# A change to a kernel

A Trainium2 kernel in raw Bass. Each change is traced through the code before it is run; then its result is given, and at the end why.

## The inputs

From the reference program:

~~~python
kernel_name = 'mk_seq_postln_d1_jaxref_r8_4c2d12'
_drawn_inputs = setup_inputs
def setup_inputs(seed: int=0):
    np.random.seed(seed)
    _w = jnp.asarray
    def _L0_attn_setup():
        import jax, jax.numpy as jnp
        import numpy as np
        HEADS = 4
        DIM_HEAD = 32
        EPS = 1e-05
        key = jax.random.key(seed)
        ks = jax.random.split(key, 6)
        b, n, dim = (8, 512, 128)
        hidden = HEADS * DIM_HEAD
        x = jax.random.normal(ks[0], (b, n, dim), dtype=jnp.float32)
        gamma = jnp.ones((1, 1, dim), dtype=jnp.float32)
        beta = jnp.zeros((1, 1, dim), dtype=jnp.float32)
        w_qkv = jax.random.normal(ks[1], (dim, hidden * 3), dtype=jnp.float32) / np.sqrt(dim)
        w_out = jax.random.normal(ks[2], (hidden, dim), dtype=jnp.float32) / np.sqrt(hidden)
        b_out = jnp.zeros((dim,), dtype=jnp.float32)
        return {'x': x, 'gamma': gamma, 'beta': beta, 'w_qkv': w_qkv, 'w_out': w_out, 'b_out': b_out}
    _L0_attn_in = _L0_attn_setup()
    def _L0_ffn_setup():
        import jax, jax.numpy as jnp
        import numpy as np
        B, S, D, H, E, K = (2, 256, 128, 256, 8, 2)
        key = jax.random.key(seed)
        ks = jax.random.split(key, 9)
        sc_d = 1.0 / np.sqrt(D)
        sc_h = 1.0 / np.sqrt(H)
        return {'x': jax.random.normal(ks[0], (B, S, D), dtype=jnp.float32), 'w_router': jax.random.normal(ks[1], (E, D), dtype=jnp.float32) * sc_d, 'Wg': jax.random.normal(ks[2], (E, H, D), dtype=jnp.float32) * sc_d, 'Wu': jax.random.normal(ks[3], (E, H, D), dtype=jnp.float32) * sc_d, 'Wd': jax.random.normal(ks[4], (E, D, H), dtype=jnp.float32) * sc_h, 'sg': jax.random.normal(ks[5], (H, D), dtype=jnp.float32) * sc_d, 'su': jax.random.normal(ks[6], (H, D), dtype=jnp.float32) * sc_d, 'sd': jax.random.normal(ks[7], (D, H), dtype=jnp.float32) * sc_h}
    _L0_ffn_in = _L0_ffn_setup()
    _d = {'L0_attn_x': _L0_attn_in['x'], 'L0_attn_gamma': _L0_attn_in['gamma'], 'L0_attn_beta': _L0_attn_in['beta'], 'L0_attn_w_qkv': _L0_attn_in['w_qkv'], 'L0_attn_w_out': _L0_attn_in['w_out'], 'L0_attn_b_out': _L0_attn_in['b_out'], 'L0_ffn_w_router': _L0_ffn_in['w_router'], 'L0_ffn_Wg': _L0_ffn_in['Wg'], 'L0_ffn_Wu': _L0_ffn_in['Wu'], 'L0_ffn_Wd': _L0_ffn_in['Wd'], 'L0_ffn_sg': _L0_ffn_in['sg'], 'L0_ffn_su': _L0_ffn_in['su'], 'L0_ffn_sd': _L0_ffn_in['sd']}
    _x0 = _d['L0_attn_x']
    _d['L0_attn_x'] = jax.random.normal(jax.random.fold_in(jax.random.key(seed), 1), (8, 512, 128), dtype=_x0.dtype)
    del _x0
    return _d
def setup_inputs(seed=0):
    import zlib
    import numpy as np
    out = dict(_drawn_inputs(seed))
    spreads = {'L0_attn_gamma': (1.0, 0.2), 'L0_attn_beta': (0.0, 0.1), 'L0_attn_b_out': (0.0, 0.1)}
    factors = {}
    for name, (base, spread) in spreads.items():
        noise = np.random.default_rng([zlib.crc32(name.encode()), seed]).standard_normal(out[name].shape)
        drawn = base * np.exp(spread * noise) if base else spread * noise
        out[name] = jnp.asarray(drawn.astype(out[name].dtype))
    for name, factor in factors.items():
        out[name] = (out[name] * factor).astype(out[name].dtype)
    return out
~~~

## The kernel

This version passes the check below.

~~~python
import concourse.bass as bass
from concourse import mybir
from contextlib import ExitStack
class Tile:
    def __init__(self, t, parity):
        self.t, self.p = t, parity
    def next(self):
        return Tile(self.t + 1, 1 - self.p)
    def prev(self):
        return Tile(self.t - 1, 1 - self.p)
def build(nc, x_d, small_d, bout_d, experts_d, out_d):
    F32, F32R, U32 = mybir.dt.float32, mybir.dt.float32r, mybir.dt.uint32
    ALU = mybir.AluOpType
    ACT = mybir.ActivationFunctionType
    AX = mybir.AxisListType
    B, N, D = x_d.shape
    P = 128
    C = N // P
    NX = experts_d.shape[0]
    E = NX - 1
    H = (experts_d.shape[2]) // 3
    HH = H // P
    NH = NX * HH
    NG = E * HH
    HEADS, DH = 4, 32
    EPS = 1e-5
    LAST = B - 1
    R = 3
    LAG = 3
    WD = 2 * H
    ctx = ExitStack()
    with ctx:
        def sb(name, shape, dt=F32):
            return ctx.enter_context(nc.sbuf_tensor(name, shape, dt))
        def sem(name):
            return ctx.enter_context(nc.semaphore(name))
        w_raw = sb("w_raw", [P, NX, 3 * H])
        w_hi = sb("w_hi", [P, NX, 3 * H], F32R)
        w_lo = sb("w_lo", [P, NX, 3 * H], F32R)
        small = sb("small", [P, 4 * P + E + 2])
        wk, wv, wout, wqT = (small[:, i * P:(i + 1) * P] for i in range(4))
        router_raw = small[:, 4 * P:4 * P + E]
        gamma = small[:, 4 * P + E:4 * P + E + 1]
        beta = small[:, 4 * P + E + 1:4 * P + E + 2]
        router_hi = sb("router_hi", [P, E], F32R)
        router_lo = sb("router_lo", [P, E], F32R)
        bout = sb("bout", [P, D])
        ident = sb("ident", [P, P])
        head_mask = sb("head_mask", [P, P])
        iota = sb("iota", [P, E], U32)
        neg_half = sb("neg_half", [P, C])
        euler = sb("euler", [P, C])
        x_all = sb("x_all", [P, B, C, D])
        stats_all = sb("stats_all", [P, B, C, 6])
        mv_all = sb("mv_all", [P, B, C, 2])
        vareps_all = sb("vareps_all", [P, B, C])
        rstd_all = sb("rstd_all", [P, B, C])
        xhat = sb("xhat", [P, C, D])
        xnT = sb("xnT", [P, N])
        expT = sb("expT", [P, N])
        kneg = sb("kneg", [P, 1])
        ksum = sb("ksum", [P, 1])
        kinv = sb("kinv", [P, 1])
        probT = sb("probT", [P, N])
        prob = sb("prob", [P, C, P])
        av = sb("av", [P, P])
        ctxm = sb("ctxm", [P, P])
        ctxo = sb("ctxo", [P, D])
        mix = sb("mix", [P, D])
        x_plus = sb("x_plus", [P, C, D])
        x_twice = sb("x_twice", [P, C, D])
        res = sb("res", [P, C, D])
        stats = sb("stats", [P, C, 6])
        mv = sb("mv", [P, C, 2])
        vareps = sb("vareps", [P, C])
        rstd = sb("rstd", [P, C])
        x1 = [sb(f"x1_{i}", [P, C, D]) for i in range(2)]
        x1_hi = [sb(f"x1_hi{i}", [P, N], F32R) for i in range(2)]
        x1_lo = [sb(f"x1_lo{i}", [P, N], F32R) for i in range(2)]
        logits = sb("logits", [P, C, E])
        top = sb("top", [P, C, 8])
        topi = sb("topi", [P, C, 8], U32)
        gap = sb("gap", [P, C])
        gap_exp = sb("gap_exp", [P, C])
        den = sb("den", [P, C])
        weights = sb("weights", [P, C, 2])
        chosen = sb("chosen", [P, C, 2, E])
        chosen_w = sb("chosen_w", [P, C, 2, E])
        comb = sb("comb", [P, C, E])
        combT = sb("combT", [E, N])
        gate = sb("gate", [P, E, N])
        act_g = [sb(f"act_g{i}", [P, N]) for i in range(R)]
        hid = [sb(f"hid{i}", [P, N]) for i in range(R)]
        gated = [sb(f"gated{i}", [P, N]) for i in range(R)]
        h_hi = [sb(f"h_hi{i}", [P, N], F32R) for i in range(R)]
        h_lo = [sb(f"h_lo{i}", [P, N], F32R) for i in range(R)]
        yT = sb("yT", [P, N])
        res2 = sb("res2", [P, C, D])
        stats2 = sb("stats2", [P, C, 6])
        mv2 = sb("mv2", [P, C, 2])
        vareps2 = sb("vareps2", [P, C])
        rstd2 = sb("rstd2", [P, C])
        out_sb = sb("out_sb", [P, C, D])
        def bank(name):
            return ctx.enter_context(nc.psum_tensor(name, [P, N], F32))
        ps_g = [bank(f"ps_g{i}") for i in range(R)]
        ps_u = [bank(f"ps_u{i}") for i in range(R)]
        ps_y = bank("ps_y")
        ps_a = bank("ps_a")
        comb_dram = nc.dram_tensor("comb_dram", [B, E, N], F32, kind="Internal").ap()
        x_loaded = [sem(f"x_loaded{b}") for b in range(B)]
        small_loaded, bout_loaded = sem("small_loaded"), sem("bout_loaded")
        w_loaded = [sem(f"w_loaded{i}") for i in range(NX)]
        w_hi_done, w_lo_dve, w_lo_pool = sem("w_hi_done"), sem("w_lo_dve"), sem("w_lo_pool")
        router_hi_done, router_lo_done = sem("router_hi_done"), sem("router_lo_done")
        ident_zero, consts_done, mask_done = sem("ident_zero"), sem("consts_done"), sem("mask_done")
        mask_zero = sem("mask_zero")
        stats_all_done, mv_all_done = sem("stats_all_done"), sem("mv_all_done")
        vareps_all_done, rstd_all_done = sem("vareps_all_done"), sem("rstd_all_done")
        xhat_done, xhatT_done, xn_done = sem("xhat_done"), sem("xhatT_done"), sem("xn_done")
        k_done, kmax_done, exp_done = sem("k_done"), sem("kmax_done"), sem("exp_done")
        kinv_done, probT_done, probt_done = sem("kinv_done"), sem("probT_done"), sem("probt_done")
        prob_done, av_done, av_copied = sem("prob_done"), sem("av_done"), sem("av_copied")
        ctx_done, ctxm_done = sem("ctx_done"), sem("ctxm_done")
        ctxo_done, ctxo_copied = sem("ctxo_done"), sem("ctxo_copied")
        mix_done, mix_copied, attn_done = sem("mix_done"), sem("mix_copied"), sem("attn_done")
        x_plus_done, x_twice_done, res_done = sem("x_plus_done"), sem("x_twice_done"), sem("res_done")
        stats_done, mv_done = sem("stats_done"), sem("mv_done")
        vareps_done, rstd_done, x1_done = sem("vareps_done"), sem("rstd_done"), sem("x1_done")
        x1T_done, x1_hi_done, x1_lo_done = sem("x1T_done"), sem("x1_hi_done"), sem("x1_lo_done")
        logits_done, logits_copied = sem("logits_done"), sem("logits_copied")
        top_done, gap_done, gap_exp_done = sem("top_done"), sem("gap_done"), sem("gap_exp_done")
        den_done, w0_done, weights_done = sem("den_done"), sem("w0_done"), sem("weights_done")
        topi_done, chosen_done, chosen_w_done = sem("topi_done"), sem("chosen_done"), sem("chosen_w_done")
        comb_done, combT_done, combT_copied = sem("comb_done"), sem("combT_done"), sem("combT_copied")
        comb_stored = sem("comb_stored")
        gate_loaded = [sem(f"gate_loaded{e}") for e in range(E)]
        g_done, u_done, silu_done = sem("g_done"), sem("u_done"), sem("silu_done")
        hid_done, gated_done = sem("hid_done"), sem("gated_done")
        h_hi_done, h_lo_done, down_done = sem("h_hi_done"), sem("h_lo_done"), sem("down_done")
        y_copied, y_turned, res2_done = sem("y_copied"), sem("y_turned"), sem("res2_done")
        stats2_done, mv2_done = sem("stats2_done"), sem("mv2_done")
        vareps2_done, rstd2_done = sem("vareps2_done"), sem("rstd2_done")
        out_ready, out_stored = sem("out_ready"), sem("out_stored")
        class Slots:
            XT, K, EXP, PROB, AV, CTX, CTXO, MIX, ATT = 0, 1, 2, 5, 6, 7, 8, 9, 10
            NORM1, X1T, ROUTE, GAP, COMB = 11, 13, 14, 15, 17
            Y, NORM2 = 4, 5
        class FirstSlots(Slots):
            XT, K, EXP, PROB, AV, CTX, CTXO, MIX, ATT = 3, 4, 5, 6, 7, 8, 9, 10, 11
            NORM1, X1T, ROUTE, GAP, COMB = 12, 14, 15, 16, 17
        DVE_SPLITS = 6
        def bcast(ap, shape):
            return ap.to_broadcast(shape)
        waited = {e: sem(f"waited_{n}") for e, n in ((nc.vector, "dve"), (nc.gpsimd, "pool"), (nc.sync, "sp"))}
        def wait_apart(eng, semaphore, value):
            eng.wait_ge(semaphore, value)
            if not isinstance(value, int):
                eng.sem_inc(waited[eng], 1)
        block = ctx.enter_context(nc.Block())
        def steps(eng, step):
            step(Tile(0, 0), True, False)
            with eng.Fori(0, (B - 2) // 2) as i:
                step(Tile(i * 2 + 1, 1), False, False)
                step(Tile(i * 2 + 2, 0), False, False)
            step(Tile(LAST, LAST % 2), False, True)
        @block.sync
        def _(sp):
            x_view = x_d.rearrange("b (c p) d -> b p c d", p=P)
            def load_x(b):
                sp.dma_start(x_all[:, b, :, :], x_view[b]).then_inc(x_loaded[b], 16)
            def load_expert(e):
                sp.dma_start(w_raw[:, e, :], experts_d[e]).then_inc(w_loaded[e], 16)
            load_x(0)
            sp.dma_start(small[:, :], small_d).then_inc(small_loaded, 16)
            load_expert(0)
            sp.dma_start(bout[:, :], bout_d.partition_broadcast(P)).then_inc(bout_loaded, 16)
            load_x(1)
            for e in range(1, NX):
                load_expert(e)
            for b in range(2, B):
                load_x(b)
            def spread_gates(a):
                wait_apart(sp, combT_copied, a.t + 1)
                sp.dma_start(comb_dram[a.t], combT[:, :]).then_inc(comb_stored, 16)
                wait_apart(sp, comb_stored, a.t * 16 + 16)
                for e in range(E):
                    if not (isinstance(a.t, int) and a.t == 0):
                        sp.wait_ge(gated_done, (a.t - 1) * NG + HH * (e + 1))
                    sp.dma_start(gate[:, e, :], comb_dram[a.t, e].partition_broadcast(P))\
                      .then_inc(gate_loaded[e], 16)
            def store(t):
                wait_apart(sp, out_ready, t.t + 1)
                sp.dma_start(out_d.rearrange("b (c p) d -> b p c d", p=P)[t.t], out_sb[:, :, :])\
                  .then_inc(out_stored, 16)
            def step(t, first, last):
                if first:
                    spread_gates(t)
                else:
                    store(t.prev())
                if not last:
                    spread_gates(t.next())
            steps(sp, step)
            store(Tile(LAST, 0))
            sp.wait_ge(out_stored, 16 * B)
        @block.gpsimd
        def _(pool):
            pool.memset(ident[:, :], 0.0).then_inc(ident_zero, 1)
            pool.memset(neg_half[:, :], -0.5)
            pool.memset(euler[:, :], 2.718281828459045)
            pool.iota(iota[:, :], pattern=[[1, E]], base=0, channel_multiplier=0)
            pool.wait_ge(ident_zero, 1)
            pool.affine_select(out=ident[:, :], in_=ident[:, :], compare_op=ALU.not_equal, fill=1.0,
                               base=0, pattern=[[-1, P]], channel_multiplier=1).then_inc(consts_done, 1)
            pool.wait_ge(consts_done, 1)
            def inverse_root(out, var, tmp, var_ready, n, tmp_done, done):
                wait_apart(pool, var_ready, n)
                pool.tensor_scalar(tmp, var, EPS, None, ALU.add).then_inc(tmp_done, 1)
                pool.wait_ge(tmp_done, n)
                pool.tensor_tensor(out, tmp, neg_half[:, :], ALU.pow).then_inc(done, 1)
            def twice_x(a):
                if isinstance(a.t, int) and a.t < 2:
                    pool.wait_ge(x_loaded[a.t], 16)
                    pool.wait_ge(bout_loaded, 16)
                if not (isinstance(a.t, int) and a.t == 0):
                    wait_apart(pool, res_done, a.t)
                pool.tensor_tensor(x_plus[:, :, :], x_all[:, a.t, :, :],
                                   bout[:, None, :].to_broadcast([P, C, D]), ALU.add).then_inc(x_plus_done, 1)
                wait_apart(pool, x_plus_done, a.t + 1)
                pool.tensor_tensor(x_twice[:, :, :], x_plus[:, :, :], x_all[:, a.t, :, :], ALU.add)\
                    .then_inc(x_twice_done, 1)
            def norm_x(b):
                inverse_root(rstd_all[:, b, :], mv_all[:, b, :, 1], vareps_all[:, b, :],
                             mv_all_done, b + 1, vareps_all_done, rstd_all_done)
            def split_weights(e):
                pool.wait_ge(w_hi_done, e + 1)
                pool.tensor_tensor(w_lo[:, e, :], w_raw[:, e, :], w_hi[:, e, :].bitcast(F32), ALU.subtract)\
                    .then_inc(w_lo_pool, 1)
            def norm1(a):
                inverse_root(rstd[:, :], mv[:, :, 1], vareps[:, :], mv_done, a.t + 1, vareps_done, rstd_done)
            def gap_power(a):
                pool.wait_ge(gap_done, a.t + 1)
                pool.tensor_tensor(gap_exp[:, :], euler[:, :], gap[:, :], ALU.pow).then_inc(gap_exp_done, 1)
            def norm2(t):
                inverse_root(rstd2[:, :], mv2[:, :, 1], vareps2[:, :], mv2_done, t.t + 1, vareps2_done, rstd2_done)
            norm_x(0)
            twice_x(Tile(0, 0))
            norm_x(1)
            for e in range(DVE_SPLITS, NX):
                split_weights(e)
            norm1(Tile(0, 0))
            def gate_half(t, j):
                e = j // HH - 1
                n = t.t * NH + j
                if j % HH == 0:
                    pool.wait_ge(gate_loaded[e], t.t * 16 + 16)
                pool.wait_ge(hid_done, n + 1)
                if not (isinstance(n, int) and n < R):
                    pool.wait_ge(h_lo_done, n - R + 1)
                pool.tensor_tensor(gated[j % R][:, :], hid[j % R][:, :], gate[:, e, :], ALU.mult)\
                    .then_inc(gated_done, 1)
            def step(t, first, last):
                a = None if last else t.next()
                S = FirstSlots if first else Slots
                for j in range(NH):
                    if j >= HH:
                        gate_half(t, j)
                    if first:
                        if j == 0:
                            gap_power(t)
                        if j >= 3 and j % 2 and j // 2 + 1 < B:
                            norm_x(j // 2 + 1)
                    if not last:
                        if j == 1:
                            twice_x(a)
                        if j == S.NORM1:
                            norm1(a)
                        if j == S.GAP:
                            gap_power(a)
                    if not first and j == S.NORM2:
                        norm2(t.prev())
            steps(pool, step)
            norm2(Tile(LAST, 0))
        @block.scalar
        def _(act):
            act.wait_ge(small_loaded, 16)
            act.activation(router_hi[:, :], router_raw, ACT.Copy).then_inc(router_hi_done, 1)
            def split_weights(e):
                act.wait_ge(w_loaded[e], 16)
                act.activation(w_hi[:, e, :], w_raw[:, e, :], ACT.Copy).then_inc(w_hi_done, 1)
            def norm_out(a):
                act.wait_ge(xhatT_done, a.t + 1)
                act.activation(xnT[:, :], ps_a[:, :], ACT.Identity, bias=beta, scale=gamma)\
                   .then_inc(xn_done, 1)
            def exps(a):
                act.wait_ge(kmax_done, a.t + 1)
                act.activation(expT[:, :], ps_a[:, :], ACT.Exp, bias=kneg[:, :], accum_out=ksum[:, :])\
                   .then_inc(exp_done, 1)
            def copy(a, dst, src, ready, done):
                act.wait_ge(ready, a.t + 1)
                act.activation(dst, src, ACT.Copy).then_inc(done, 1)
            def copy_prob(a):
                copy(a, prob[:, :, :].rearrange("p c d -> p (c d)"), ps_a[:, :], probt_done, prob_done)
            def copy_ctxo(a):
                copy(a, ctxo[:, :], ps_a[:, 0:D], ctxo_done, ctxo_copied)
            def copy_mix(a):
                copy(a, mix[:, :], ps_a[:, 0:D], mix_done, mix_copied)
            def x1_high(a):
                copy(a, x1_hi[a.p][:, :], ps_a[:, :], x1T_done, x1_hi_done)
            def copy_combT(a):
                if not (isinstance(a.t, int) and a.t == 0):
                    act.wait_ge(comb_stored, a.t * 16)
                copy(a, combT[:, :], ps_a[0:E, :], combT_done, combT_copied)
            def copy_y(t):
                act.wait_ge(down_done, t.t * NH + NH)
                act.activation(yT[:, :], ps_y[:, :], ACT.Copy).then_inc(y_copied, 1)
            zero = Tile(0, 0)
            norm_out(zero)
            split_weights(0)
            exps(zero)
            split_weights(1)
            split_weights(2)
            copy_prob(zero)
            split_weights(3)
            split_weights(4)
            split_weights(5)
            copy_ctxo(zero)
            copy_mix(zero)
            for e in range(6, NX):
                split_weights(e)
            x1_high(zero)
            def silu(t, j):
                n = t.t * NH + j
                act.wait_ge(g_done, n + 1)
                if not (isinstance(n, int) and n < R):
                    act.wait_ge(hid_done, n - R + 1)
                act.activation(act_g[j % R][:, :], ps_g[j % R][:, :], ACT.Silu).then_inc(silu_done, 1)
            def high(t, j):
                n = t.t * NH + j
                if j < HH:
                    act.wait_ge(hid_done, n + 1)
                else:
                    act.wait_ge(gated_done, t.t * NG + j - HH + 1)
                if not (isinstance(n, int) and n < R):
                    act.wait_ge(down_done, n - R + 1)
                act.activation(h_hi[j % R][:, :], gated[j % R][:, :], ACT.Copy).then_inc(h_hi_done, 1)
            def step(t, first, last):
                a = None if last else t.next()
                S = FirstSlots if first else Slots
                for j in range(NH):
                    if not first and j == LAG:
                        copy_y(t.prev())
                    silu(t, j)
                    if j > 0:
                        high(t, j - 1)
                    elif not first:
                        high(t.prev(), NH - 1)
                    if first and j == 2:
                        copy_combT(t)
                    if not last:
                        if j == S.XT:
                            norm_out(a)
                        if j == S.EXP:
                            exps(a)
                        if j == S.PROB:
                            copy_prob(a)
                        if j == S.CTXO:
                            copy_ctxo(a)
                        if j == S.MIX:
                            copy_mix(a)
                        if j == S.X1T:
                            x1_high(a)
                        if j == S.COMB:
                            copy_combT(a)
            steps(act, step)
            high(Tile(LAST, 1), NH - 1)
            copy_y(Tile(LAST, 1))
        @block.vector
        def _(dve):
            dve.memset(head_mask[:, :], 0.0).then_inc(mask_zero, 1)
            dve.wait_ge(mask_zero, 1)
            for h in range(HEADS):
                s = slice(h * DH, (h + 1) * DH)
                last = dve.memset(head_mask[s, s], DH ** -0.5)
            last.then_inc(mask_done, 1)
            def norm_stats(x, st, m, ready, value, n, st_done, m_done):
                dve.wait_ge(ready, value)
                for c in range(C):
                    last = dve.bn_stats(st[:, c, :], x[:, c, :])
                last.then_inc(st_done, 1)
                wait_apart(dve, st_done, n)
                for c in range(C):
                    last = dve.bn_aggr(m[:, c, :], st[:, c, :])
                last.then_inc(m_done, 1)
            def normalise(a):
                dve.wait_ge(rstd_all_done, a.t + 1 if isinstance(a.t, int) and a.t < 2 else B)
                for c in range(C):
                    last = dve.tensor_scalar(xhat[:, c, :], x_all[:, a.t, c, :], mv_all[:, a.t, c, 0:1],
                                             rstd_all[:, a.t, c:c + 1], ALU.subtract, ALU.mult)
                last.then_inc(xhat_done, 1)
            def key_max(a):
                dve.wait_ge(k_done, a.t + 1)
                dve.tensor_reduce(kneg[:, :], ps_a[:, :], AX.X, ALU.max, negate=True).then_inc(kmax_done, 1)
            def probabilities(a):
                dve.wait_ge(exp_done, a.t + 1)
                dve.reciprocal(kinv[:, :], ksum[:, :]).then_inc(kinv_done, 1)
                dve.wait_ge(kinv_done, a.t + 1)
                dve.tensor_scalar(probT[:, :], expT[:, :], kinv[:, :], None, ALU.mult).then_inc(probT_done, 1)
            def copy_av(a):
                dve.wait_ge(av_done, a.t + 1)
                dve.tensor_scalar(av[:, :], ps_a[:, 0:P], gamma, beta, ALU.mult, ALU.add)\
                   .then_inc(av_copied, 1)
            def mask_heads(a):
                dve.wait_ge(ctx_done, a.t + 1)
                dve.tensor_tensor(ctxm[:, :], ps_a[:, 0:P], head_mask[:, :], ALU.mult).then_inc(ctxm_done, 1)
            def residual(a):
                dve.wait_ge(attn_done, a.t + 1)
                dve.wait_ge(x_twice_done, a.t + 1)
                dve.tensor_tensor(res[:, :, :].rearrange("p c d -> p (c d)"), ps_a[:, :],
                                  x_twice[:, :, :].rearrange("p c d -> p (c d)"), ALU.add).then_inc(res_done, 1)
                norm_stats(res, stats, mv, res_done, a.t + 1, a.t + 1, stats_done, mv_done)
            def first_norm(a):
                dve.wait_ge(rstd_done, a.t + 1)
                for c in range(C):
                    last = dve.tensor_scalar(x1[a.p][:, c, :], res[:, c, :], mv[:, c, 0:1], rstd[:, c:c + 1],
                                             ALU.subtract, ALU.mult)
                last.then_inc(x1_done, 1)
            def x1_low(a):
                dve.wait_ge(x1_hi_done, a.t + 1)
                dve.tensor_tensor(x1_lo[a.p][:, :], ps_a[:, :], x1_hi[a.p][:, :].bitcast(F32), ALU.subtract)\
                   .then_inc(x1_lo_done, 1)
            def best_two(a):
                dve.wait_ge(logits_done, a.t + 1)
                dve.tensor_copy(logits[:, :, :].rearrange("p c e -> p (c e)"), ps_a[:, 0:C * E])\
                   .then_inc(logits_copied, 1)
                wait_apart(dve, logits_copied, a.t + 1)
                for c in range(C):
                    last = dve.max(top[:, c, :], logits[:, c, :])
                last.then_inc(top_done, 1)
                dve.wait_ge(top_done, a.t + 1)
                dve.tensor_tensor(gap[:, :], top[:, :, 1], top[:, :, 0], ALU.subtract).then_inc(gap_done, 1)
                for c in range(C):
                    last = dve.max_index(topi[:, c, :], top[:, c, :], logits[:, c, :])
                last.then_inc(topi_done, 1)
                dve.wait_ge(topi_done, a.t + 1)
                dve.tensor_tensor(chosen[:, :, :, :], iota[:, None, None, :].to_broadcast([P, C, 2, E]),
                                  topi[:, :, 0:2, None].to_broadcast([P, C, 2, E]), ALU.is_equal)\
                   .then_inc(chosen_done, 1)
            def combine_weights(a):
                dve.wait_ge(gap_exp_done, a.t + 1)
                dve.tensor_scalar(den[:, :], gap_exp[:, :], 1.0, None, ALU.add).then_inc(den_done, 1)
                dve.wait_ge(den_done, a.t + 1)
                dve.reciprocal(weights[:, :, 0], den[:, :]).then_inc(w0_done, 1)
                dve.wait_ge(w0_done, a.t + 1)
                dve.tensor_tensor(weights[:, :, 1], gap_exp[:, :], weights[:, :, 0], ALU.mult)\
                   .then_inc(weights_done, 1)
                dve.wait_ge(weights_done, a.t + 1)
                dve.wait_ge(chosen_done, a.t + 1)
                dve.tensor_tensor(chosen_w[:, :, :, :], chosen[:, :, :, :],
                                  weights[:, :, :, None].to_broadcast([P, C, 2, E]), ALU.mult)\
                   .then_inc(chosen_w_done, 1)
                dve.wait_ge(chosen_w_done, a.t + 1)
                dve.tensor_tensor(comb[:, :, :], chosen_w[:, :, 0, :], chosen_w[:, :, 1, :], ALU.add)\
                   .then_inc(comb_done, 1)
            def last_residual(t):
                dve.wait_ge(y_turned, t.t + 1)
                dve.tensor_tensor(res2[:, :, :].rearrange("p c d -> p (c d)"), ps_a[:, :],
                                  x1[t.p][:, :, :].rearrange("p c d -> p (c d)"), ALU.add).then_inc(res2_done, 1)
                norm_stats(res2, stats2, mv2, res2_done, t.t + 1, t.t + 1, stats2_done, mv2_done)
            def last_norm(t):
                dve.wait_ge(rstd2_done, t.t + 1)
                if not (isinstance(t.t, int) and t.t == 0):
                    dve.wait_ge(out_stored, t.t * 16)
                for c in range(C):
                    last = dve.tensor_scalar(out_sb[:, c, :], res2[:, c, :], mv2[:, c, 0:1], rstd2[:, c:c + 1],
                                             ALU.subtract, ALU.mult)
                last.then_inc(out_ready, 1)
            def split_weights(e):
                dve.wait_ge(w_hi_done, e + 1)
                dve.tensor_tensor(w_lo[:, e, :], w_raw[:, e, :], w_hi[:, e, :].bitcast(F32), ALU.subtract)\
                   .then_inc(w_lo_dve, 1)
            def stats_x(b):
                norm_stats(x_all[:, b, :, :], stats_all[:, b, :, :], mv_all[:, b, :, :], x_loaded[b], 16,
                           b + 1, stats_all_done, mv_all_done)
            zero = Tile(0, 0)
            stats_x(0)
            dve.wait_ge(router_hi_done, 1)
            dve.tensor_tensor(router_lo[:, :], router_raw, router_hi[:, :].bitcast(F32), ALU.subtract)\
               .then_inc(router_lo_done, 1)
            normalise(zero)
            stats_x(1)
            split_weights(0)
            key_max(zero)
            split_weights(1)
            probabilities(zero)
            split_weights(2)
            copy_av(zero)
            mask_heads(zero)
            for e in range(3, DVE_SPLITS):
                split_weights(e)
            residual(zero)
            first_norm(zero)
            x1_low(zero)
            def product(t, j):
                n = t.t * NH + j
                dve.wait_ge(silu_done, n + 1)
                dve.wait_ge(u_done, n + 1)
                if not (isinstance(n, int) and n < R):
                    dve.wait_ge(h_lo_done, n - R + 1)
                dst = gated if j < HH else hid
                dve.tensor_tensor(dst[j % R][:, :], ps_u[j % R][:, :], act_g[j % R][:, :], ALU.mult)\
                   .then_inc(hid_done, 1)
            def low(t, j):
                n = t.t * NH + j
                dve.wait_ge(h_hi_done, n + 1)
                dve.tensor_tensor(h_lo[j % R][:, :], gated[j % R][:, :], h_hi[j % R][:, :].bitcast(F32),
                                  ALU.subtract).then_inc(h_lo_done, 1)
            def step(t, first, last):
                a = None if last else t.next()
                S = FirstSlots if first else Slots
                for j in range(NH):
                    if not last and j == 0:
                        normalise(a)
                    product(t, j)
                    if j > 0:
                        low(t, j - 1)
                    elif not first:
                        low(t.prev(), NH - 1)
                    if first:
                        if j == 0:
                            best_two(t)
                        if j == 1:
                            combine_weights(t)
                        if j >= 2 and j % 2 == 0 and j // 2 + 1 < B:
                            stats_x(j // 2 + 1)
                    if not first:
                        if j == S.Y:
                            last_residual(t.prev())
                        if j == S.NORM2 + 1:
                            last_norm(t.prev())
                    if not last:
                        if j == S.K:
                            key_max(a)
                        if j == S.EXP:
                            probabilities(a)
                        if j == S.AV:
                            copy_av(a)
                        if j == S.CTX:
                            mask_heads(a)
                        if j == S.ATT:
                            residual(a)
                        if j == S.NORM1:
                            first_norm(a)
                        if j == S.X1T:
                            x1_low(a)
                        if j == S.ROUTE:
                            best_two(a)
                        if j == S.ROUTE + 1:
                            combine_weights(a)
            steps(dve, step)
            low(Tile(LAST, 1), NH - 1)
            last_residual(Tile(LAST, 1))
            last_norm(Tile(LAST, 1))
        @block.tensor
        def _(pe):
            def turn(dst, src, n=P):
                for c in range(C):
                    last = pe.transpose(dst[0:n, c * P:(c + 1) * P], src(c), ident[:, :])
                return last
            def turn_x(a):
                pe.wait_ge(xhat_done, a.t + 1)
                if not (isinstance(a.t, int) and a.t == 0):
                    pe.wait_ge(combT_copied, a.t)
                turn(ps_a, lambda c: xhat[:, c, :]).then_inc(xhatT_done, 1)
            def keys(a):
                pe.wait_ge(xn_done, a.t + 1)
                pe.matmul(ps_a[:, :], wk, xnT[:, :], start=True, stop=True).then_inc(k_done, 1)
            def turn_prob(a):
                pe.wait_ge(probT_done, a.t + 1)
                if not (isinstance(a.t, int) and a.t < 2):
                    pe.wait_ge(res2_done, a.t - 1)
                turn(ps_a, lambda c: probT[:, c * P:(c + 1) * P]).then_inc(probt_done, 1)
            def weigh_x(a):
                pe.wait_ge(prob_done, a.t + 1)
                for c in range(C):
                    last = pe.matmul(ps_a[:, 0:P], xhat[:, c, :], prob[:, c, :], start=c == 0, stop=c == C - 1)
                last.then_inc(av_done, 1)
            def context(a):
                pe.wait_ge(av_copied, a.t + 1)
                pe.matmul(ps_a[:, 0:P], wv, av[:, :], start=True, stop=True).then_inc(ctx_done, 1)
            def context_out(a):
                pe.wait_ge(ctxm_done, a.t + 1)
                pe.matmul(ps_a[:, 0:D], ctxm[:, :], wout, start=True, stop=True).then_inc(ctxo_done, 1)
            def mix_queries(a):
                pe.wait_ge(ctxo_copied, a.t + 1)
                pe.matmul(ps_a[:, 0:D], wqT, ctxo[:, :], start=True, stop=True).then_inc(mix_done, 1)
            def attend(a):
                pe.wait_ge(mix_copied, a.t + 1)
                for c in range(C):
                    last = pe.matmul(ps_a[:, c * D:(c + 1) * D], xnT[:, c * P:(c + 1) * P], mix[:, :],
                                     start=True, stop=True)
                last.then_inc(attn_done, 1)
            def turn_x1(a):
                pe.wait_ge(x1_done, a.t + 1)
                turn(ps_a, lambda c: x1[a.p][:, c, :]).then_inc(x1T_done, 1)
            def route(a):
                pe.wait_ge(x1_lo_done, a.t + 1)
                for c in range(C):
                    s = slice(c * P, (c + 1) * P)
                    for i, (l, r) in enumerate(((x1_hi, router_hi), (x1_hi, router_lo), (x1_lo, router_hi))):
                        last = pe.matmul(ps_a[:, c * E:(c + 1) * E], l[a.p][:, s], r[:, :], start=i == 0, stop=i == 2)
                last.then_inc(logits_done, 1)
            def turn_comb(a):
                pe.wait_ge(comb_done, a.t + 1)
                turn(ps_a, lambda c: comb[:, c, :], E).then_inc(combT_done, 1)
            def turn_y(t, ready=None):
                pe.wait_ge(y_copied, t.t + 1)
                if ready:
                    pe.wait_ge(*ready)
                turn(ps_a, lambda c: yT[:, c * P:(c + 1) * P]).then_inc(y_turned, 1)
            def three(dst, e, col, hi, lo, start, stop):
                w = slice(col, col + P)
                pe.matmul(dst, w_hi[:, e, w], hi, start=start, stop=False)
                pe.matmul(dst, w_hi[:, e, w], lo, start=False, stop=False)
                return pe.matmul(dst, w_lo[:, e, w], hi, start=False, stop=stop)
            def up(t, j, first):
                e, h = j // HH, j % HH
                n = t.t * NH + j
                if j == 0:
                    pe.wait_ge(x1_lo_done, t.t + 1)
                if first and h == 0:
                    if e < DVE_SPLITS:
                        pe.wait_ge(w_lo_dve, e + 1)
                    else:
                        pe.wait_ge(w_lo_pool, e - DVE_SPLITS + 1)
                free = not (isinstance(n, int) and n < R)
                if free:
                    pe.wait_ge(silu_done, n - R + 1)
                three(ps_g[j % R][:, :], e, h * P, x1_hi[t.p][:, :], x1_lo[t.p][:, :], True, True)\
                    .then_inc(g_done, 1)
                if free:
                    pe.wait_ge(hid_done, n - R + 1)
                three(ps_u[j % R][:, :], e, H + h * P, x1_hi[t.p][:, :], x1_lo[t.p][:, :], True, True)\
                    .then_inc(u_done, 1)
            def down(t, j):
                e, h = j // HH, j % HH
                pe.wait_ge(h_lo_done, t.t * NH + j + 1)
                if j == 0 and not (isinstance(t.t, int) and t.t == 0):
                    pe.wait_ge(y_copied, t.t)
                three(ps_y[:, :], e, WD + h * P, h_hi[j % R][:, :], h_lo[j % R][:, :], j == 0, j == NH - 1)\
                    .then_inc(down_done, 1)
            zero = Tile(0, 0)
            pe.wait_ge(consts_done, 1)
            turn_x(zero)
            pe.wait_ge(small_loaded, 16)
            keys(zero)
            turn_prob(zero)
            weigh_x(zero)
            context(zero)
            context_out(zero)
            mix_queries(zero)
            attend(zero)
            turn_x1(zero)
            pe.wait_ge(router_lo_done, 1)
            def step(t, first, last):
                a = None if last else t.next()
                S = FirstSlots if first else Slots
                for j in range(NH):
                    up(t, j, first)
                    if first:
                        if j == 0:
                            route(t)
                        if j == 2:
                            turn_comb(t)
                    if not last:
                        if j == S.XT:
                            turn_x(a)
                        if j == S.K:
                            keys(a)
                    if not first and j == S.Y:
                        turn_y(t.prev(), None if last else (exp_done, a.t + 1))
                    if not last:
                        if j == S.PROB:
                            turn_prob(a)
                        if j == S.AV:
                            weigh_x(a)
                        if j == S.CTX:
                            context(a)
                        if j == S.CTXO:
                            context_out(a)
                        if j == S.MIX:
                            mix_queries(a)
                        if j == S.ATT:
                            attend(a)
                        if j == S.X1T:
                            turn_x1(a)
                        if j == S.ROUTE:
                            route(a)
                        if j == S.COMB:
                            turn_comb(a)
                    if j >= LAG:
                        down(t, j - LAG)
                    elif not first:
                        down(t.prev(), NH - LAG + j)
            steps(pe, step)
            end = Tile(LAST, 1)
            for j in range(NH - LAG, NH):
                down(end, j)
            turn_y(end)
def kernel(**inputs):
    import numpy as np
    import concourse.bacc as bacc
    from concourse import mybir as mb
    from concourse.bass_utils import run_bass_kernel_spmd
    a = {k: np.asarray(v) for k, v in inputs.items()}
    D = a["L0_attn_x"].shape[2]
    hidden = a["L0_attn_w_qkv"].shape[1] // 3
    w = a["L0_attn_w_qkv"]
    def up(m):
        return np.swapaxes(m, -1, -2)
    def down(m):
        m = np.swapaxes(m, -1, -2)
        m = m.reshape(*m.shape[:-2], m.shape[-2] // 128, 128, D)
        m = np.swapaxes(m, -3, -2)
        return m.reshape(*m.shape[:-2], -1)
    shared = np.concatenate([up(a["L0_ffn_sg"]), up(a["L0_ffn_su"]), down(a["L0_ffn_sd"])], axis=-1)
    routed = np.concatenate([up(a["L0_ffn_Wg"]), up(a["L0_ffn_Wu"]), down(a["L0_ffn_Wd"])], axis=-1)
    small = [w[:, hidden:2 * hidden], w[:, 2 * hidden:], a["L0_attn_w_out"], w[:, 0:hidden].T,
             a["L0_ffn_w_router"].T, a["L0_attn_gamma"].reshape(D, 1), a["L0_attn_beta"].reshape(D, 1)]
    arrays = {
        "x": a["L0_attn_x"],
        "small": np.concatenate(small, axis=1),
        "bout": a["L0_attn_b_out"],
        "experts": np.concatenate([shared[None], routed], axis=0),
    }
    arrays = {k + "_in": np.ascontiguousarray(v) for k, v in arrays.items()}
    nc = bacc.Bacc("TRN2", target_bir_lowering=False, num_devices=1)
    args = [nc.dram_tensor(k, v.shape, mb.dt.from_np(v.dtype), kind="ExternalInput").ap()
            for k, v in arrays.items()]
    out = nc.dram_tensor("out", a["L0_attn_x"].shape, mb.dt.float32, kind="ExternalOutput").ap()
    build(nc, *args, out)
    r = run_bass_kernel_spmd(nc, [arrays], core_ids=[0])
    return r.results[0]["out"]
~~~

## The check

Each version is built for the chip and then run in the instruction-level simulator with its race detector on. The run must end, and the outputs must be finite and agree with the reference within bounds. A version can fail by a data race, a semaphore race, a deadlock, NaN or inf, wrong values, a read of memory that it has not written, or a refusal by the build. The simulator fills memory that was never written with NaN and refuses most reads of bytes that still belong to an earlier tile. The race detector takes semaphore waits and drains, with what follows from them, as order. Queue order serves between TensorE's matmuls and transposes, except in the row-tile case below; on another engine it does not order a compute instruction's write after an earlier compute instruction's read, whatever the distance. It also counts as data races, when nothing orders them, two engines on one PSUM bank and 32-partition quadrant, reads included; two matmuls from different row tiles of one tiling mode into one bank and quadrant; and two Pool instructions in which different Q7 cores both read or both write the same 16 partitions, the cores being counted from each operand's start partition. A wait on an engine's compute instruction covers its earlier compute instructions. Most reads of SBUF or PSUM bytes last written under another tensor's name are refused, padding included.

## Change 1, to the kernel above

~~~diff
--- before.py
+++ after.py
@@ -143,12 +143,10 @@
         vareps2_done, rstd2_done = sem("vareps2_done"), sem("rstd2_done")
         out_ready, out_stored = sem("out_ready"), sem("out_stored")
         class Slots:
-            XT, K, EXP, PROB, AV, CTX, CTXO, MIX, ATT = 0, 1, 2, 5, 6, 7, 8, 9, 10
-            NORM1, X1T, ROUTE, GAP, COMB = 11, 13, 14, 15, 17
-            Y, NORM2 = 4, 5
+            XT, K, Y, PROB, AV, CTX, CTXO, MIX, ATT, X1T, ROUTE, COMB = 0, 1, 3, 4, 5, 6, 7, 8, 9, 13, 14, 16
         class FirstSlots(Slots):
-            XT, K, EXP, PROB, AV, CTX, CTXO, MIX, ATT = 3, 4, 5, 6, 7, 8, 9, 10, 11
-            NORM1, X1T, ROUTE, GAP, COMB = 12, 14, 15, 16, 17
+            ROUTE0, XT, COMB0, K = 0, 1, 2, 3
+            PROB, AV, CTX, CTXO, MIX, ATT, X1T, ROUTE, COMB = 6, 7, 8, 9, 10, 11, 14, 15, 17
         DVE_SPLITS = 6
         def bcast(ap, shape):
             return ap.to_broadcast(shape)
@@ -266,18 +264,18 @@
                     if j >= HH:
                         gate_half(t, j)
                     if first:
-                        if j == 0:
+                        if j == S.ROUTE0:
                             gap_power(t)
                         if j >= 3 and j % 2 and j // 2 + 1 < B:
                             norm_x(j // 2 + 1)
                     if not last:
                         if j == 1:
                             twice_x(a)
-                        if j == S.NORM1:
+                        if j == S.ATT + 1:
                             norm1(a)
-                        if j == S.GAP:
+                        if j == S.ROUTE:
                             gap_power(a)
-                    if not first and j == S.NORM2:
+                    if not first and j == S.Y + 4:
                         norm2(t.prev())
             steps(pool, step)
             norm2(Tile(LAST, 0))
@@ -350,28 +348,30 @@
                 for j in range(NH):
                     if not first and j == LAG:
                         copy_y(t.prev())
+                    if first and j == S.COMB0 + 1:
+                        copy_combT(t)
+                    if not last:
+                        if j == S.XT + 1:
+                            norm_out(a)
+                        if j == S.PROB + 1:
+                            copy_prob(a)
+                        if j == S.CTXO + 1:
+                            copy_ctxo(a)
+                        if j == S.MIX + 1:
+                            copy_mix(a)
+                        if j == S.X1T + 1:
+                            x1_high(a)
+                        if j == S.COMB + 1:
+                            copy_combT(a)
                     silu(t, j)
+                    if not last and j == S.K + 1:
+                        exps(a)
                     if j > 0:
                         high(t, j - 1)
                     elif not first:
                         high(t.prev(), NH - 1)
-                    if first and j == 2:
-                        copy_combT(t)
-                    if not last:
-                        if j == S.XT:
-                            norm_out(a)
-                        if j == S.EXP:
-                            exps(a)
-                        if j == S.PROB:
-                            copy_prob(a)
-                        if j == S.CTXO:
-                            copy_ctxo(a)
-                        if j == S.MIX:
-                            copy_mix(a)
-                        if j == S.X1T:
-                            x1_high(a)
-                        if j == S.COMB:
-                            copy_combT(a)
+                if first:
+                    copy_combT(a)
             steps(act, step)
             high(Tile(LAST, 1), NH - 1)
             copy_y(Tile(LAST, 1))
@@ -466,6 +466,7 @@
                 dve.wait_ge(y_turned, t.t + 1)
                 dve.tensor_tensor(res2[:, :, :].rearrange("p c d -> p (c d)"), ps_a[:, :],
                                   x1[t.p][:, :, :].rearrange("p c d -> p (c d)"), ALU.add).then_inc(res2_done, 1)
+            def last_stats(t):
                 norm_stats(res2, stats2, mv2, res2_done, t.t + 1, t.t + 1, stats2_done, mv2_done)
             def last_norm(t):
                 dve.wait_ge(rstd2_done, t.t + 1)
@@ -519,47 +520,51 @@
                 a = None if last else t.next()
                 S = FirstSlots if first else Slots
                 for j in range(NH):
-                    if not last and j == 0:
-                        normalise(a)
-                    product(t, j)
-                    if j > 0:
-                        low(t, j - 1)
-                    elif not first:
-                        low(t.prev(), NH - 1)
                     if first:
-                        if j == 0:
+                        if j == S.ROUTE0 + 1:
                             best_two(t)
-                        if j == 1:
+                        if j == S.COMB0:
                             combine_weights(t)
-                        if j >= 2 and j % 2 == 0 and j // 2 + 1 < B:
-                            stats_x(j // 2 + 1)
-                    if not first:
-                        if j == S.Y:
+                    else:
+                        if j == S.Y + 1:
                             last_residual(t.prev())
-                        if j == S.NORM2 + 1:
+                        if j == S.Y + 4:
+                            last_stats(t.prev())
+                        if j == S.Y + 6:
                             last_norm(t.prev())
                     if not last:
-                        if j == S.K:
+                        if j == S.XT:
+                            normalise(a)
+                        if j == S.K + 1:
                             key_max(a)
-                        if j == S.EXP:
+                        if j == S.PROB:
                             probabilities(a)
-                        if j == S.AV:
+                        if j == S.AV + 1:
                             copy_av(a)
-                        if j == S.CTX:
+                        if j == S.CTX + 1:
                             mask_heads(a)
-                        if j == S.ATT:
+                        if j == S.ATT + 1:
                             residual(a)
-                        if j == S.NORM1:
+                        if j == S.X1T:
                             first_norm(a)
-                        if j == S.X1T:
+                        if j == S.X1T + 1:
                             x1_low(a)
-                        if j == S.ROUTE:
+                        if j == S.ROUTE + 1:
                             best_two(a)
-                        if j == S.ROUTE + 1:
+                        if j == S.COMB:
                             combine_weights(a)
+                    if j >= 2:
+                        low(t, j - 2)
+                    elif not first:
+                        low(t.prev(), NH - 2 + j)
+                    product(t, j)
+                    if first and j >= 2 and j % 2 == 0 and j // 2 + 1 < B:
+                        stats_x(j // 2 + 1)
             steps(dve, step)
+            low(Tile(LAST, 1), NH - 2)
             low(Tile(LAST, 1), NH - 1)
             last_residual(Tile(LAST, 1))
+            last_stats(Tile(LAST, 1))
             last_norm(Tile(LAST, 1))
         @block.tensor
         def _(pe):
@@ -667,19 +672,22 @@
                 S = FirstSlots if first else Slots
                 for j in range(NH):
                     up(t, j, first)
+                    if j >= LAG:
+                        down(t, j - LAG)
+                    elif not first:
+                        down(t.prev(), NH - LAG + j)
                     if first:
-                        if j == 0:
+                        if j == S.ROUTE0:
                             route(t)
-                        if j == 2:
+                        if j == S.COMB0:
                             turn_comb(t)
+                    if not first and j == S.Y:
+                        turn_y(t.prev(), None if last else (exp_done, a.t + 1))
                     if not last:
                         if j == S.XT:
                             turn_x(a)
                         if j == S.K:
                             keys(a)
-                    if not first and j == S.Y:
-                        turn_y(t.prev(), None if last else (exp_done, a.t + 1))
-                    if not last:
                         if j == S.PROB:
                             turn_prob(a)
                         if j == S.AV:
@@ -698,10 +706,6 @@
                             route(a)
                         if j == S.COMB:
                             turn_comb(a)
-                    if j >= LAG:
-                        down(t, j - LAG)
-                    elif not first:
-                        down(t.prev(), NH - LAG + j)
             steps(pe, step)
             end = Tile(LAST, 1)
             for j in range(NH - LAG, NH):
~~~

### Trace

1. The diff, hunk by hunk.
- Slots: the ps_a slot numbers change. `Slots` has XT=0, K=1, Y=3, PROB=4 … X1T=13, ROUTE=14, COMB=16. `FirstSlots` has ROUTE0=0, XT=1, COMB0=2, K=3, PROB=6 … X1T=14, ROUTE=15, COMB=17. EXP, NORM1, GAP and NORM2 go.
- Pool: `gap_power`, `norm1` and `norm2` are placed by the new names.
- ACT: the ps_a copies move before `silu(t, j)`, one trip after their PE slot; `exps` comes after `silu`; for the first tile `copy_combT(a)` follows the loop.
- DVE: `last_stats` is split from `last_residual`; ps_a readers move before `low` and `product`; `low` lags by 2; one more `low` is in the tail.
- PE: `down` moves ahead of the ps_a work, and `turn_y` ahead of `turn_x`. The bodies of `turn_x`, `turn_comb` and `route` do not change.

2. Constants. NX = 9 and H = 256, so HH = 2, NH = 18, NG = 16, R = LAG = 3, B = 8. Trips run j = 0..17. No buffer or shape is added, so no space sum is needed.

3. Names. Every slot that the new code reads has a definition: `S.ROUTE0` and `S.COMB0` exist only in `FirstSlots`, and each use sits under `first`, the Pool test `if j == S.ROUTE0` included, which is inside `if first`. On ACT, `first and j == S.COMB0 + 1` short-circuits. Nothing is undefined at build.

4. Does the first tile lose `copy_combT(a)`? COMB + 1 = 18 is past j = 17, so the in-loop test never fires there, and the added `if first: copy_combT(a)` after the loop supplies it. For `Slots`, COMB + 1 = 17 fires. Each tile gets one copy.

5. Does the lag of 2 in `low` starve `product`? At n = 3, `product` waits `h_lo_done` ≥ 1, and `low(t, 0)` was issued at j = 2. At n = 5 it wants 3, and `low(3)` at j = 5 comes before it, by which time 4 are queued. In later tiles, j = 0 runs `low(t.prev(), 16)` and j = 1 runs `low(t.prev(), 17)`; the tail adds 16 and 17 of the last tile. All 18 are counted once per tile.

6. First trips of PE in `step(Tile(0,0), True, False)`, with a = Tile(1,1). At j = 0: `up(t,0)`, then `route(t)`, which waits `x1_lo_done` ≥ 1, given by the prologue's `x1_low(zero)`. Logits land in ps_a and `logits_done` becomes 1. At j = 1: `up(t,1)`. Its waits on silu and hid are skipped since n < 3. Then `if j == S.XT` with XT = 1 issues `turn_x(a)`.

7. What does that `turn_x(a)` wait on? The body is `pe.wait_ge(xhat_done, a.t + 1)`, which is 2, and then, since a.t = 1 is not 0, `pe.wait_ge(combT_copied, a.t)`, which is 1. `xhat_done` = 2 can come: DVE at j = 1 runs `best_two(t)`, then `normalise(a)` with `rstd_all_done` ≥ 2, which Pool's prologue `norm_x(1)` supplies. The question is who raises `combT_copied` to 1.

8. The only increment of `combT_copied` is in `copy_combT`, through `copy(a, combT[:, :], ps_a[0:E, :], combT_done, combT_copied)`. For tile 0 ACT places it at `S.COMB0 + 1` = 3, and it waits `combT_done` ≥ 1. `combT_done` is raised only by `turn_comb`. For tile 0 PE issues `turn_comb(t)` at `j == S.COMB0`, that is j = 2. That lies after `turn_x(a)` at j = 1 in PE's own stream. No `turn_comb` stands in PE's prologue, which ends with `turn_x1(zero)` and a wait on `router_lo_done`.

9. Could PE pass the wait? A wait on a queue blocks what follows in that engine's program. The Trainium skill's TensorE page allows only LDWEIGHTS to be pulled ahead, with matmuls kept in program order, so `turn_comb` at j = 2 cannot overtake the `turn_x` at j = 1. The cycle is: PE `turn_x(1)` needs `combT_copied` ≥ 1, which needs ACT `copy_combT(0)`, which needs `combT_done` ≥ 1, which needs PE `turn_comb(0)`, behind the same `turn_x(1)`.

10. Was the order right before? XT was 3 in `FirstSlots`, and `turn_comb(t)` ran at j = 2, ahead of it. The new XT = 1 moves the first over the second while the wait keeps its value of a.t.

11. ACT gives a second view of the same stall. At j = 2 it issues `norm_out(a)`, since XT + 1 = 2, and this waits `xhatT_done` ≥ 2, which the blocked `turn_x(1)` would give. So ACT stops before `silu(t,2)` and before the j = 3 copy. DVE then stops at `product(t,2)`, waiting `silu_done` ≥ 3, and SP at `combT_copied` ≥ 1.

12. Does anything race before the stall? `route(t)` writes ps_a after `x1_low` has read it, through `x1_lo_done`. `best_two(t)` reads ps_a after `logits_done`. `normalise(a)` rewrites xhat, whose last PE readers, `weigh_x(zero)`, were covered when DVE's `copy_av` waited `av_done`. `twice_x(a)` on Pool waits `res_done` ≥ 1 before overwriting `x_plus` and `x_twice`. `high(t,0)` and `low(t,0)` touch gated[0], h_hi[0] and h_lo[0] after `hid_done` and `h_hi_done`. No unordered pair appears among them.

13. Steady trips, briefly. In `Slots`, XT = 0 needs `combT_copied` for the tile that the previous step turned at COMB = 16 and ACT copied at 17, earlier in PE's program. `turn_y` at Y = 3 waits `exp_done`, whose `exps` sits on ACT at K + 1 = 2. These would be reachable, but the run does not get there.

14. Weighing. The cycle of steps 7 to 9 is certain on every schedule and sits in tile 0, trip 1, before any output is stored. No fault that precedes it was found. The forecast is a hang with PE waiting on `combT_copied`.

Verdict before the run: it deadlocks (chance of passing: 2 in 100).

### Result

The version deadlocked.

~~~text
DeadlockException: Deadlock detected!
simulate(): machine quiescent with 44 timeline(s) still parked — deadlock:
  core 0 I-1546: parked on SemWait { wait: SyncWait { sync_type: semaphore, id: 187, ant_name: Some("silu_done"), wait_mode: sem_ge_imm, wait_value: Some(3), wait_reg: None }, receive_overhead_ns: 11 }
  core 0 I-2604: parked on SemWait { wait: SyncWait { sync_type: semaphore, id: 175, ant_name: Some("combT_copied"), wait_mode: sem_ge_imm, wait_value: Some(1), wait_reg: None }, receive_overhead_ns: 29 }
~~~

## Trying a fix

Steps 7 to 9 found it. I-2604 is parked on `combT_copied` at 1, a value that both `turn_x` and SP await; I-1546's `silu_done` at 3 fits `product(t, 2)` in step 11. Only two of 44 timelines are printed. Tile 0 needs COMB0 before XT.

~~~diff
--- before.py
+++ after.py
@@ -146,5 +146,5 @@
             XT, K, Y, PROB, AV, CTX, CTXO, MIX, ATT, X1T, ROUTE, COMB = 0, 1, 3, 4, 5, 6, 7, 8, 9, 13, 14, 16
         class FirstSlots(Slots):
-            ROUTE0, XT, COMB0, K = 0, 1, 2, 3
+            ROUTE0, COMB0, XT, K = 0, 1, 2, 3
             PROB, AV, CTX, CTXO, MIX, ATT, X1T, ROUTE, COMB = 6, 7, 8, 9, 10, 11, 14, 15, 17
         DVE_SPLITS = 6
~~~

PE now issues `turn_comb(0)` at j = 1 and `turn_x(1)` at j = 2. DVE runs `best_two(t)` then `combine_weights(t)` at j = 1, and ACT copies combT at j = 2, before `norm_out(a)` at j = 3. `normalise(a)` still precedes `stats_x(2)`, and K stays 3. No buffer or count changes. The remaining risk is an ordering fault in the steady trips, which the hang hid; a recount of their ps_a handovers found none. Chance of passing: 90 in 100.

The patched version passed the check.

The run confirms that the cycle is gone and that no other fault was hidden behind it in the simulator; the patched version was not run on a chip. The patch cures the fault and adds no wait. It gives up placing `turn_x(1)` between `route(0)` and `turn_comb(0)`, and DVE now runs `combine_weights(t)` right after `best_two(t)`, with no `product` between. `turn_x(1)` still comes one trip earlier than before the change.

## Why change 1 failed

The rule is the code's own wait order: a wait on an engine's queue cannot be met by an increment that depends on a later instruction of the same queue. Before the change, `XT = 3` came after `turn_comb(t)` at j == 2, and this protected the wait in `turn_x`. A chip would hang too (not run): the Trainium skill's page on debugging hangs lists unsatisfiable semaphore waits as a cause.

The trace in hindsight. The forecast was right. Steps 7 to 9 decided it, and step 11 also foresaw the parked `silu_done` ≥ 3 on DVE. Step 13's slots 16 and 17 leave out tile 1, which the first step turns at COMB = 17 and ACT copies after its loop, as step 4 has it. The result settles that the run stops in a hang and that nothing earlier is reported, as step 12 found. Step 13 looked at trips that the failing run never reaches; the patched version, which leaves their slots as they were, bears them out.

To carry over. When a change moves a step to an earlier slot on an engine, follow each wait it carries back to the increment, and check that the chain does not pass through an instruction now later in the same engine's program. If it does, restore the order of the two steps, or reverse the waits that guard the shared PSUM bank along with the order.
